# A change to a kernel

A Trainium2 kernel in raw Bass for eight cores. Each change is traced through the code before it is run; then its result is given, and at the end why.

## The inputs

From the reference program:

~~~python
kernel_name = 'mk_seq_postln_d1_jaxref_r8_d8bcbc'
_drawn_inputs = setup_inputs
def setup_inputs(seed: int=0):
    np.random.seed(seed)
    _w = jnp.asarray
    def _L0_attn_setup():
        import jax, jax.numpy as jnp
        import numpy as np
        NUM_HEADS = 16
        key = jax.random.key(seed)
        ks = jax.random.split(key, 5)
        B, S, D = (2, 256, 128)
        q = jax.random.normal(ks[0], (B, S, D), dtype=jnp.float32)
        k = jax.random.normal(ks[1], (B, S, D), dtype=jnp.float32)
        v = jax.random.normal(ks[2], (B, S, D), dtype=jnp.float32)
        in_w = jax.random.normal(ks[3], (3 * D, D), dtype=jnp.float32) * 0.02
        qkv_bias = jnp.zeros((3 * D,), dtype=jnp.float32)
        out_w = jax.random.normal(ks[4], (D, D), dtype=jnp.float32) * 0.02
        out_b = jnp.zeros((D,), dtype=jnp.float32)
        return {'q': q, 'k': k, 'v': v, 'in_w': in_w, 'qkv_bias': qkv_bias, 'out_w': out_w, 'out_b': out_b}
    _L0_attn_in = _L0_attn_setup()
    def _L0_ffn_setup():
        import jax, jax.numpy as jnp
        import numpy as np
        DIM = 128
        HIDDEN = 384
        SCALE = 1.0 / 127.0
        def _dequant(w_int, dtype):
            return w_int.astype(dtype) * jnp.asarray(SCALE, dtype)
        key = jax.random.key(seed)
        k_x, k_g, k_u, k_d = jax.random.split(key, 4)
        x = jax.random.normal(k_x, (4, 256, DIM), dtype=jnp.float32)
        w_gate = jax.random.randint(k_g, (HIDDEN, DIM), -127, 128, dtype=jnp.int32)
        w_up = jax.random.randint(k_u, (HIDDEN, DIM), -127, 128, dtype=jnp.int32)
        w_down = jax.random.randint(k_d, (DIM, HIDDEN), -127, 128, dtype=jnp.int32)
        return {'x': x, 'w_gate': w_gate, 'w_up': w_up, 'w_down': w_down}
    _L0_ffn_in = _L0_ffn_setup()
    _d = {'L0_attn_q': _L0_attn_in['q'], 'L0_attn_k': _L0_attn_in['k'], 'L0_attn_v': _L0_attn_in['v'], 'L0_attn_in_w': _L0_attn_in['in_w'], 'L0_attn_qkv_bias': _L0_attn_in['qkv_bias'], 'L0_attn_out_w': _L0_attn_in['out_w'], 'L0_attn_out_b': _L0_attn_in['out_b'], 'L0_ffn_w_gate': _L0_ffn_in['w_gate'], 'L0_ffn_w_up': _L0_ffn_in['w_up'], 'L0_ffn_w_down': _L0_ffn_in['w_down']}
    _x0 = _d['L0_attn_q']
    _d['L0_attn_q'] = jax.random.normal(jax.random.fold_in(jax.random.key(seed), 1), (8, 512, 128), dtype=_x0.dtype)
    del _x0
    return _d
def setup_inputs(seed=0):
    import zlib
    import numpy as np
    out = dict(_drawn_inputs(seed))
    spreads = {'L0_attn_qkv_bias': (0.0, 0.1), 'L0_attn_out_b': (0.0, 0.1)}
    factors = {'L0_attn_in_w': 8.0}
    for name, (base, spread) in spreads.items():
        noise = np.random.default_rng([zlib.crc32(name.encode()), seed]).standard_normal(out[name].shape)
        drawn = base * np.exp(spread * noise) if base else spread * noise
        out[name] = jnp.asarray(drawn.astype(out[name].dtype))
    for name, factor in factors.items():
        out[name] = (out[name] * factor).astype(out[name].dtype)
    return out
~~~

## The kernel

This version passes the check below. Parts that the changes do not touch are left out, as marked.

~~~python
from contextlib import ExitStack
import numpy as np
import concourse.bass as bass
from concourse import mybir
from concourse.bass_utils import run_bass_kernel_spmd
ALU = mybir.AluOpType
ACT = mybir.ActivationFunctionType
AX = mybir.AxisListType
F32 = mybir.dt.float32
BF16 = mybir.dt.bfloat16
I32 = mybir.dt.int32
NCORES = 8
P = 128
S = 512
D = 128
H = 16
HD = D // H
HID = 384
C = HID // P
J = 4
G = H // J
HALVES = 2
HALF = S // HALVES
NT = HALF // P
KT = S // P
UNITS = HALVES * G
TILES = NT * J
PAIRS = H // 2
SLOTS = 8
# ... lines 30 to 60 stand in the diff
    out_rows = out.rearrange("(h t p) d -> h p t d", h=HALVES, p=P)
    with ExitStack() as ctx:
        def sb(name, shape, dt=F32):
            return ctx.enter_context(nc.sbuf_tensor(name, shape, dt))
        def sem(name):
            return ctx.enter_context(nc.semaphore(name))
# ... lines 67 to 79 stand in the diff
        k_stack = sb("k_stack", [P, PAIRS, S], BF16)
        warm = sb("warm", [P, S], BF16)
        primer = sb("primer", [P, 5])
        v_rows = sb("v_rows", [P, KT, P])
        v_ones = sb("v_ones", [P, G, KT, J, OROWS])
        neg_max = sb("neg_max", [P, 2, 2, TILES // 2])
        ident_bf = sb("ident_bf", [P, P], BF16)
# ... lines 87 to 94 left out
        xT_biased = sb("xT_biased", [P, HALF])
        y1_sum = sb("y1_sum", [P, NT, P])
        x1, result = (sb(name, [P, HALVES, NT, P]) for name in ("x1", "result"))
        norm1, norm2 = ([sb(f"{name}{k}", [P, HALVES, NT, *width]) for name, width in
                         (("stats", (6,)), ("mean_var", (2,)), ("rstd", ()), ("var_eps", ()))] for k in (1, 2))
        x1T = sb("x1T", [P, HALVES, HALF])
        silu, hidden = (sb(name, [P, C, HALF]) for name in ("silu", "hidden"))
        last_silu, last_hidden = (sb(name, [P, NT, HID]) for name in ("last_silu", "last_hidden"))
        ps_a = ctx.enter_context(nc.psum_tensor("ps_a", [P, BANKS, S], F32))
        ps_b = ctx.enter_context(nc.psum_tensor("ps_b", [P, BANKS, S], F32))
# ... lines 105 to 111 stand in the diff
        q_made, k_made, v_made = sem("q_made"), sem("k_made"), sem("v_made")
        q_first, k_first = sem("q_first"), sem("k_first")
        q_rested, k_rested = sem("q_rested"), sem("k_rested")
        q_second, k_second = sem("q_second"), sem("k_second")
# ... lines 116 to 123 stand in the diff
        v_kept, v_filled = sem("v_kept"), sem("v_filled")
        w_scaled, x_bias_added = sem("w_scaled"), sem("x_bias_added")
        a_scored, a_reduced = sem("a_scored"), sem("a_reduced")
        max_split, shift_turned, shift_kept = sem("max_split"), sem("shift_turned"), sem("shift_kept")
        ident_made, spread_set = sem("ident_made"), sem("spread_set")
        b_scored, exp_done, pv_done = sem("b_scored"), sem("exp_done"), sem("pv_done")
        o_kept, o_turned, recip_made, o_rows_made = sem("o_kept"), sem("o_turned"), sem("recip_made"), sem("o_rows_made")
        rows_turned, rows_kept, out_made = sem("rows_turned"), sem("rows_kept"), sem("out_made")
        stats1, stats2, mv1, mv2 = sem("stats1"), sem("stats2"), sem("mv1"), sem("mv2")
        var1, var2, rstd1, rstd2 = sem("var1"), sem("var2"), sem("rstd1"), sem("rstd2")
        rows_biased, y1_added = sem("rows_biased"), sem("y1_added")
        std2 = sem("std2")
        last_kept = sem("last_kept")
        x1_made, x1T_made, x1T_kept = sem("x1_made"), sem("x1T_made"), sem("x1T_kept")
        gate_made, up_made, silu_done = sem("gate_made"), sem("up_made"), sem("silu_done")
        last_gates, last_ups, last_silu_done = sem("last_gates"), sem("last_ups"), sem("last_silu_done")
        last_hidden_done, last_down = sem("last_hidden_done"), sem("last_down")
        hidden_done, down_made = sem("hidden_done"), sem("down_made")
        result_made, last_result_made, stored = sem("result_made"), sem("last_result_made"), sem("stored")
# ... lines 143 to 147 left out
        def b_bank(m):
            if m in A_BANKS:
                return ps_a[:, A_BANKS[m], :]
            return ps_b[:, (m if m < WIDE_FROM + BANKS else m - WIDE_FROM - BANKS - len(A_BANKS)) % BANKS, :]
        def b_bank_free(m):
            if m in A_BANKS:
                return a_reduced, UNITS * TILES - BANKS + A_BANKS[m]
# ... lines 155 to 160 stand in the diff
            return min(UNITS * TILES, LEAD + m + min(m, GROWTH))
        block = ctx.enter_context(nc.Block())
# ... lines 163 to 194 stand in the diff
                fill_q(1, 2 * g)
                fill_q(1, 2 * g + 1)
                fill_shift(g + 2)
            fill_shift(2 * G - 2)
            fill_shift(2 * G - 1)
            sp.wait_ge(result_made, NT)
            sp.dma_start(out_rows[0], result[:, 0, :, :]).then_inc(stored, 16)
            for t in range(NT):
                sp.wait_ge(last_result_made, t + 1)
                sp.dma_start(out_rows[1][:, t, :], result[:, 1, t, :]).then_inc(stored, 16)
            sp.wait_ge(stored, 16 * (1 + NT))
        @block.tensor
        def _(pe):
            pe.wait_ge(warm_set, 1)
            def keep_warm_in(bank, count):
                for _ in range(count):
                    pe.matmul(bank, warm[:, 0:P], warm[:, :], start=True, stop=True)
            keep_warm_in(ps_a[:, 0, :], 8)
# ... lines 213 to 260 stand in the diff
                p, hh = head(g, j)
                rows = slice(HEAD_ROWS * hh, HEAD_ROWS * (hh + 1))
                if u in DIRECT:
                    if b < 2:
# ... lines 265 to 274 stand in the diff
                        last = pe.matmul(b_bank(m)[:, HALF * i:HALF * (i + 1)], k_stack[rows, p, k0:k0 + P],
                                         q_stack[rows, half, g, j // 2, :], start=True, stop=True)
                else:
                    t = kp
                    for kt in range(KT):
                        last = pe.matmul(b_bank(m)[:, P * kt:P * (kt + 1)], k_stack[rows, p, P * kt:P * (kt + 1)],
                                         q_stack[rows, half, g, j // 2, P * t:P * (t + 1)], start=True, stop=True)
                last.then_inc(b_scored, 1)
            def weigh_values(u, kt):
                half, g = place(u)
                kp, i = divmod(kt, 2)
                if i == 0:
                    pe.wait_ge(exp_done, TILES * u + J * (kp + 1))
# ... lines 288 to 294 stand in the diff
                    last = pe.matmul(ps_o[OROWS * j:OROWS * (j + 1), 0:HALF], v_ones[:, g, kt, j, :],
# ... lines 296 to 304 stand in the diff
                                         start=True, stop=True)
                else:
                    last = pe.matmul(ps_m[0:SHIFT_ROWS, 0:P], max_parts[:, u % 2, :, :, :]
                                     .rearrange("p h c n -> p (h c n)"), ident_bf[:, :], start=True, stop=True)
                last.then_inc(shift_turned, 1)
            def weigh_last(t):
                half, g = place(UNITS - 1)
                pe.wait_ge(exp_done, TILES * (UNITS - 1) + J * (t + 1))
                pe.wait_ge(*((last_kept, t) if t else (o_kept, UNITS - 1)))
                for kt in range(KT):
                    for j in range(J):
                        last = pe.matmul(ps_o[OROWS * j:OROWS * (j + 1), 0:P], v_ones[:, g, kt, j, :],
                                         probs[:, (UNITS - 1) % 2, t, j, P * kt:P * (kt + 1)],
                                         start=(kt == 0), stop=(kt == KT - 1))
                last.then_inc(pv_done, 1)
            def turn_outputs(u, free):
                pe.wait_ge(o_kept, u + 1)
                pe.wait_ge(*free)
                for t in range(NT):
                    last = pe.transpose(ps_m[:, t * P:(t + 1) * P], o_raw[:, u % 2, t * P:(t + 1) * P], ident)
                last.then_inc(o_turned, 1)
            def turn_last(t, free):
                pe.wait_ge(last_kept, t + 1)
                pe.wait_ge(*free)
                pe.transpose(ps_m[:, t * P:(t + 1) * P], o_raw[:, (UNITS - 1) % 2, t * P:(t + 1) * P], ident
                             ).then_inc(o_turned, 1)
            def turn_last_rows(t):
                pe.wait_ge(o_rows_made, UNITS + t)
                pe.transpose(ps_m[:, t * P:(t + 1) * P], o_rows[:, 1, t, :], ident).then_inc(rows_turned, 1)
            def turn_rows(free):
                pe.wait_ge(o_rows_made, G)
                pe.wait_ge(*free)
                for t in range(NT):
                    last = pe.transpose(ps_m[:, t * P:(t + 1) * P], o_rows[:, 0, t, :], ident)
                last.then_inc(rows_turned, 1)
            def project_out():
                pe.wait_ge(rows_kept, 1)
                pe.wait_ge(a_reduced, UNITS * TILES)
                for t in range(NT):
                    last = pe.matmul(y1[0][t], oT[:, 0, t * P:(t + 1) * P], later[:, WO:WO + P], start=True, stop=True)
# ... lines 345 to 353 left out
            def turn_x1(free):
                pe.wait_ge(x1_made, NT)
                pe.wait_ge(*free)
                for t in range(NT):
                    last = pe.transpose(ps_m[:, t * P:(t + 1) * P], x1[:, 0, t, :], ident)
# ... lines 359 to 385 left out
            def down(t, c):
                pe.wait_ge(hidden_done, c + 1)
                last = pe.matmul(y2[0][t], hidden[:, c, t * P:(t + 1) * P], w_ffn[:, 2, c * P:(c + 1) * P],
                                 start=False, stop=(c == C - 1))
                if (t, c) == (NT - 1, C - 1):
                    last.then_inc(down_made, 1)
# ... lines 392 to 394 left out
            def down_last(t, c):
                pe.wait_ge(last_hidden_done, t + 1)
                last = pe.matmul(y2[1][t], last_hidden[:, t, c * P:(c + 1) * P], w_ffn[:, 2, c * P:(c + 1) * P],
                                 start=False, stop=(c == C - 1))
                if c == C - 1:
# ... lines 400 to 414 stand in the diff
                    score_a(n)
                    if (m, i) == FIRST_SHIFT_AT:
                        turn_shift(1, (shift_filled[0], 2))
                if m == WIDE_FROM - 1:
# ... lines 419 to 425 stand in the diff
                        weigh_values(u - 1, kt)
                if s == SHIFT_AT and u >= 1:
                    turn_shift(u + 1, (shift_kept, 1) if u == 1 else (o_rows_made, u - 1))
# ... lines 429 to 501 left out
                down_last(1, c)
        @block.scalar
        def _(act):
# ... lines 505 to 537 stand in the diff
            def exponential(m):
                u, b = divmod(m, TILES)
                kp, j = divmod(b, J)
# ... lines 541 to 545 left out
            def keep_shift_rows(u, hh):
                half, g = place(u)
                row = HEAD_ROWS * hh
                act.wait_ge(shift_turned, u + 1)
                act.copy(q_stack[row:row + SHIFT_SLOTS, half, g, :, :].rearrange("c j s -> c (j s)"),
                         ps_m[row:row + SHIFT_SLOTS, :]).then_inc(shift_filled[u], 1)
            def keep_shift(u):
# ... lines 553 to 555 left out
                act.copy(shift_parts[:, u % 2, :], ps_m[0:SHIFT_ROWS, 0:P]).then_inc(shift_kept, 1)
            def keep_outputs(u):
# ... lines 558 to 560 left out
                act.copy(o_raw[:, u % 2, :], ps_o[:, 0:HALF]).then_inc(o_kept, 1)
            def keep_rows():
                act.wait_ge(rows_turned, 1)
                act.copy(oT[:, 0, :], ps_m[:, 0:HALF]).then_inc(rows_kept, 1)
            def gate_silu(c):
                act.wait_ge(up_made, c + 1)
                act.activation(silu[:, c, :], ffn_banks[c][:, 0:HALF], ACT.Silu).then_inc(silu_done, 1)
            def keep_x1T(t):
                act.wait_ge(x1T_made, 2 + t)
                cols = slice(P * t, P * (t + 1))
                act.copy(x1T[:, 1, cols], ps_m[:, cols]).then_inc(x1T_kept, 1)
# ... lines 572 to 582 stand in the diff
                    keep_outputs(u - 1)
                if (u, s) == (G + 1, 3):
                    keep_rows()
# ... lines 586 to 594 left out
            for t in range(NT):
                act.wait_ge(mv2, NT + t + 1)
                act.activation(norm2[3][:, 1, t:t + 1], norm2[1][:, 1, t, 1:2], ACT.Sqrt, bias=eps[:, 0:1]).then_inc(std2, 1)
        @block.vector
        def _(dve):
            dve.memset(warm[:, :].bitcast(F32), 0.0).then_inc(warm_set, 1)
            for parts, word in ((q_parts, 0.0), (k_parts, TWO_ONES)):
# ... lines 602 to 636 stand in the diff
                                  negate=True).then_inc(a_reduced, 1)
            def sums_inverse(u):
                dve.wait_ge(o_turned, u + 1)
                turned = ps_m[:, 0:HALF].rearrange("p (t j r) -> p t j r", t=NT, j=J)
                dve.reciprocal(recip[:, u % 2, :, :], turned[:, :, :, HD]).then_inc(recip_made, 1)
            def finish_heads(u):
                half, g = place(u)
                turned = ps_m[:, 0:HALF].rearrange("p (t j r) -> p t j r", t=NT, j=J)
                dve.wait_ge(recip_made, u + 1)
                dve.tensor_tensor(o_rows[:, half, :, J * HD * g:J * HD * (g + 1)]
                                  .rearrange("p t (j d) -> p t j d", j=J), turned[:, :, :, 0:HD],
                                  recip[:, u % 2, :, :].rearrange("p t (j o) -> p t j o", o=1)
                                  .to_broadcast([P, NT, J, HD]), ALU.mult).then_inc(o_rows_made, 1)
            def keep_shift(u):
                dve.wait_ge(shift_turned, u + 1)
                dve.wait_ge(shift_filled[u - 2], 16)
                dve.tensor_copy(shift_parts[:, u % 2, :], ps_m[0:SHIFT_ROWS, 0:P]).then_inc(shift_kept, 1)
            def keep_outputs(u):
                dve.wait_ge(pv_done, 2 * u + 2)
                dve.wait_ge(o_turned, u - 1)
                dve.tensor_copy(o_raw[:, u % 2, :], ps_o[:, 0:HALF]).then_inc(o_kept, 1)
            def keep_x1T():
                dve.wait_ge(x1T_made, 1)
                dve.tensor_copy(x1T[:, 0, :], ps_m[:, 0:HALF]).then_inc(x1T_kept, 1)
            def add_rows(t):
                dve.wait_ge(out_made, 1)
                dve.wait_ge(rows_biased, 1)
                dve.tensor_tensor(y1_sum[:, t, :], y1[0][t], x_rows_biased[:, t, :], ALU.add).then_inc(y1_added, 1)
# ... lines 665 to 670 left out
            def normalize(half, t, dst, y, norm, rstd_ready, done):
                _, mean_var, rstd, _ = norm
# ... lines 673 to 678 left out
            def keep_last(t):
                dve.wait_ge(pv_done, 2 * UNITS - 1 + t)
                dve.wait_ge(o_turned, UNITS - 2)
                dve.tensor_copy(o_raw[:, (UNITS - 1) % 2, t * P:(t + 1) * P], ps_o[:, 0:P]).then_inc(last_kept, 1)
            def last_sums_inverse(t):
                dve.wait_ge(o_turned, UNITS + t)
                turned = ps_m[:, t * P:(t + 1) * P].rearrange("p (j r) -> p j r", j=J)
                dve.reciprocal(recip[:, (UNITS - 1) % 2, t, :], turned[:, :, HD]).then_inc(recip_made, 1)
            def finish_last(t):
                turned = ps_m[:, t * P:(t + 1) * P].rearrange("p (j r) -> p j r", j=J)
                dve.wait_ge(recip_made, UNITS + t)
                dve.tensor_tensor(o_rows[:, 1, t, J * HD * (G - 1):J * HD * G].rearrange("p (j d) -> p j d", j=J),
                                  turned[:, :, 0:HD],
                                  recip[:, (UNITS - 1) % 2, t, :].rearrange("p (j o) -> p j o", o=1)
                                  .to_broadcast([P, J, HD]), ALU.mult).then_inc(o_rows_made, 1)
            def keep_rows(t):
                dve.wait_ge(rows_turned, 2 + t)
                cols = slice(t * P, (t + 1) * P)
                dve.tensor_copy(oT[:, 1, cols], ps_m[:, cols]).then_inc(rows_kept, 1)
            def hidden_product(c):
                dve.wait_ge(silu_done, c + 1)
                dve.tensor_tensor(hidden[:, c, :], silu[:, c, :], ffn_banks[c][:, HALF:2 * HALF], ALU.mult
                                  ).then_inc(hidden_done, 1)
            def last_product(t):
                dve.wait_ge(last_silu_done, t + 1)
                dve.wait_ge(last_ups, C * (t + 1))
                dve.tensor_tensor(last_hidden[:, t, :], last_silu[:, t, :], up_banks[t][:, 0:HID], ALU.mult
# ... lines 706 to 713 stand in the diff
                    sums_inverse(u - 1)
                for n in range(scored_by(m), scored_by(m + 1)):
                    maxima(n)
                if s == FINISH_AT and u >= 1:
                    finish_heads(u - 1)
            keep_shift(UNITS - 1)
# ... lines 720 to 773 left out
        @block.gpsimd
        def _(pool):
            pool.memset(v_ones[:, :, :, :, :], 1.0).then_inc(ones_set, 1)
# ... lines 777 to 801 stand in the diff
                    high, low = spread[:, :, :, 0], spread[:, :, :, 1]
                else:
                    high, low = max_parts[:, u % 2, :, 0, :], max_parts[:, u % 2, :, 1, :]
                pool.wait_ge(a_reduced, TILES * (u + 1))
                if u >= 2:
                    pool.wait_ge(shift_turned, u - 1)
                pool.tensor_copy(high, neg_max[:, u % 2, :, :]).then_inc(max_split, 1)
                pool.wait_ge(max_split, 2 * u + 1)
                pool.tensor_tensor(low, neg_max[:, u % 2, :, :], high, ALU.subtract).then_inc(max_split, 1)
            def inverse_deviation(half, t, norm, mv_done, var_ready, ready):
                _, mean_var, rstd, var_eps = norm
                pool.wait_ge(mv_done, NT * half + t + 1)
                pool.tensor_tensor(var_eps[:, half, t:t + 1], mean_var[:, half, t, 1:2], eps[:, 0:1], ALU.add
                                   ).then_inc(var_ready, 1)
                pool.wait_ge(var_ready, NT * half + t + 1)
                pool.tensor_tensor(rstd[:, half, t:t + 1], var_eps[:, half, t:t + 1], minus_half[:, 0:1], ALU.pow
# ... lines 818 to 824 stand in the diff
                    inverse_deviation(half, t, norm1, mv1, var1, rstd1)
            for t in range(NT):
                inverse_deviation(0, t, norm2, mv2, var2, rstd2)
    return nc
def kernel(L0_attn_q, L0_attn_k, L0_attn_v, L0_attn_in_w, L0_attn_qkv_bias, L0_attn_out_w, L0_attn_out_b,
# ... lines 830 to 853 stand in the diff
                    [x[c, 0:HALF].reshape(NT, P, D).transpose(1, 0, 2), bias_row], axis=1))} for c in range(NCORES)]
    res = run_bass_kernel_spmd(build_program(), in_maps, core_ids=list(range(NCORES)))
    return np.stack([res.results[c]["out"] for c in range(NCORES)])
~~~

## The check

Each version is built for the chip and then run in the instruction-level simulator with its race detector on. The run must end, and the outputs must be finite and agree with the reference within bounds. A version can fail by a data race, a semaphore race, a deadlock, NaN or inf, wrong values, a read of memory that it has not written, or a refusal by the build. The simulator fills memory that was never written with NaN and refuses most reads of bytes that still belong to an earlier tile.

## Change 1, to the kernel above

~~~diff
--- before.py
+++ after.py
@@ -30,31 +30,29 @@
 SHIFT_SLOTS = 2
 WIDE_FROM = (UNITS - 2) * TILES
 A_BANKS = {WIDE_FROM + 3: 1, WIDE_FROM + 4: 2}
-Q_PART, K_PART = (0, 0, 0, 1, 1, 2), (0, 1, 2, 0, 1, 0)
 Q_SLOT, K_SLOT = (2, 5, 7), (2, 3, 4)
-PARTS = 3
 HEAD_ROWS = HD * SLOTS
 SHIFT_ROWS = 2 * TILES
 OROWS = 32
 BANKS = 3
-LEAD, GROWTH = 11, 6
+LEAD, GROWTH = 14, 3
 DIRECT = (0,)
-SPREAD_AT, FILL, FILL_STEPS = 9, 1, (2, 2, 2, 1, 1, 1, 1)
-FIRST_SHIFT_AT = (3, 1)
+SPREAD_AT, FILL_STEPS, VALUE_STEPS = 10, (0, 0, 0, 1, 1, 1, 1), (0, 2, 2)
+FIRST_SHIFT_AT = (2, 0)
 SHIFT_AT, KEEP_SHIFT_AT, LAST_SHIFT_AT = 2, 1, 1
 KEEP_AT, TURN_AT, FINISH_AT = 3, 6, 7
 EPS = 1e-5
 WEIGHT_SCALE = 1.0 / 127.0
 SCORE_SCALE = 1.0 / float(HD) ** 0.5
 TWO_ONES = float(np.uint32(0x3F803F80).view(np.float32))
-WQ, WK, BIAS_Q, BIAS_K, ONES, FIRST = 0, P, 2 * P, 2 * P + 1, 2 * P + 2, 2 * P + 3
+DIRECT_UNITS = 2
+WQ, WK, BIAS_Q, BIAS_K, MASK, FIRST = 0, P, 2 * P, 2 * P + 1, 2 * P + 2, 2 * P + 2 + 2 * DIRECT_UNITS
 WV, WO, V_BIAS, IDENT, O_BIAS, LATER = 0, P, 2 * P, 3 * P, 4 * P, 4 * P + 1
 def build_program():
     nc = bass.Bass("TRN2", target_bir_lowering=False)
     first_in = nc.dram_tensor("first_in", [P, FIRST], F32, kind="ExternalInput").ap()
     xT_in = nc.dram_tensor("xT_in", [P, S], F32, kind="ExternalInput").ap()
     later_in = nc.dram_tensor("later_in", [P, LATER], F32, kind="ExternalInput").ap()
-    pick_in = nc.dram_tensor("pick_in", [P, 2, 2, PARTS, P], BF16, kind="ExternalInput").ap()
     rows_in = nc.dram_tensor("rows_in", [P, NT + 1, P], F32, kind="ExternalInput").ap()
     ffn_in = nc.dram_tensor("ffn_in", [P, 3, HID], I32, kind="ExternalInput").ap()
     out = nc.dram_tensor("out", [S, D], F32, kind="ExternalOutput").ap()
@@ -67,13 +65,14 @@
         first = sb("first", [P, FIRST])
         xT = sb("xT", [P, S])
         later = sb("later", [P, LATER])
-        pick = sb("pick", [P, 2, 2, PARTS, P], BF16)
         w_int = sb("w_int", [P, 3, HID], I32)
         w_ffn = sb("w_ffn", [P, 3, HID])
         eps = sb("eps", [P, NT])
         minus_half = sb("minus_half", [P, NT])
         x_rows = sb("x_rows", [P, NT + 1, P])
         x_rows_biased = sb("x_rows_biased", [P, NT, P])
+        q_full, k_full = sb("q_full", [P, S]), sb("k_full", [P, S])
+        q_masked = sb("q_masked", [P, DIRECT_UNITS, 2, HALF])
         q_rest, k_rest = sb("q_rest", [P, S]), sb("k_rest", [P, S])
         q_parts, k_parts = sb("q_parts", [P, SLOTS, S], BF16), sb("k_parts", [P, SLOTS, S], BF16)
         q_stack = sb("q_stack", [P, HALVES, G, 2, HALF], BF16)
@@ -105,7 +104,7 @@
         ps_o = ctx.enter_context(nc.psum_tensor("ps_o", [P, S], F32))
         ps_m = ctx.enter_context(nc.psum_tensor("ps_m", [P, S], F32))
         first_loaded, xT_loaded, later_loaded = sem("first_loaded"), sem("xT_loaded"), sem("later_loaded")
-        pick_loaded, rows_loaded = sem("pick_loaded"), sem("rows_loaded")
+        rows_loaded = sem("rows_loaded")
         ffn_loaded = sem("ffn_loaded")
         warm_set = sem("warm_set")
         slots_set, ones_set, const_set = sem("slots_set"), sem("ones_set"), sem("const_set")
@@ -116,8 +115,8 @@
         q_split, k_split = sem("q_split"), sem("k_split")
         q_late_split, q_late_repeated = sem("q_late_split"), sem("q_late_repeated")
         q_repeated, k_repeated = sem("q_repeated"), sem("k_repeated")
-        q_picked, k_picked = sem("q_picked"), sem("k_picked")
-        q_stacked, k_stacked = sem("q_stacked"), [sem(f"k_stacked{p}") for p in range(2)]
+        q_kept, k_kept = sem("q_kept"), sem("k_kept")
+        masked = [[sem(f"masked{u}_{hh}") for hh in range(2)] for u in range(DIRECT_UNITS)]
         q_filled = [[sem(f"q_filled{half}_{p}") for p in range(PAIRS)] for half in range(HALVES)]
         k_filled = [sem(f"k_filled{p}") for p in range(PAIRS)]
         shift_filled = [sem(f"shift_filled{u}") for u in range(UNITS)]
@@ -155,6 +154,12 @@
             return exp_done, m - BANKS + 1 - (len(A_BANKS) if WIDE_FROM + BANKS < m < WIDE_FROM + 2 * BANKS + len(A_BANKS) else 0)
         def place(u):
             return divmod(u, G)
+        def tile_head(u, a):
+            t, j = divmod(a, J)
+            return t, (0, 2, 1, 3)[j] if u < DIRECT_UNITS else j
+        def pair_rows(p):
+            start = HALF // 4 * (p % 2) + 2 * HD * (p // 2)
+            return slice(start, start + 2 * HD)
         def head(g, j):
             return (J * g + j) // 2, j % 2
         def scored_by(m):
@@ -163,32 +168,37 @@
         @block.sync
         def _(sp):
             sp.dma_start(first[:, :], first_in).then_inc(first_loaded, 16)
-            sp.dma_start(pick[:, :, :, :, :], pick_in).then_inc(pick_loaded, 16)
             sp.dma_start(later[:, :], later_in).then_inc(later_loaded, 16)
             sp.dma_start(w_int[:, :, :], ffn_in).then_inc(ffn_loaded, 16)
             sp.dma_start(x_rows[:, :, :], rows_in).then_inc(rows_loaded, 16)
             def fill_q(half, p):
                 sp.dma_start(q_stack[:, half, p // 2, p % 2, :],
-                             q_parts[2 * HD * p:2 * HD * (p + 1), :, HALF * half:HALF * (half + 1)]
+                             q_parts[pair_rows(p), :, HALF * half:HALF * (half + 1)]
                              ).then_inc(q_filled[half][p], 16)
             def fill_k(p):
-                sp.dma_start(k_stack[:, p, :], k_parts[2 * HD * p:2 * HD * (p + 1), :, :]).then_inc(k_filled[p], 16)
+                sp.dma_start(k_stack[:, p, :], k_parts[pair_rows(p), :, :]).then_inc(k_filled[p], 16)
             def fill_shift(u):
                 half, g = place(u)
                 sp.wait_ge(shift_kept, u)
                 sp.dma_start(q_stack[0:P:HEAD_ROWS // 2, half, g, :, :].rearrange("c j s -> c (j s)"),
                              shift_parts[:, u % 2, :]).then_inc(shift_filled[u], 16)
             sp.wait_ge(slots_set, 2)
-            for p in range(2, PAIRS):
-                if p == 2:
-                    sp.wait_ge(k_repeated, 2)
-                    sp.wait_ge(k_split, 2)
+            sp.wait_ge(q_repeated, 2)
+            sp.wait_ge(q_split, 1)
+            fill_q(0, 0)
+            fill_q(0, 1)
+            sp.wait_ge(k_repeated, 2)
+            sp.wait_ge(k_split, 2)
+            fill_k(0)
+            fill_k(1)
+            for p in (4, 5, 2, 3, 6):
                 fill_k(p)
-                if p == 2:
-                    sp.wait_ge(q_repeated, 2)
-                    sp.wait_ge(q_split, 1)
                 fill_q(0, p)
+            for p in (2, 3):
+                sp.wait_ge(q_filled[0][p], 16)
             fill_shift(1)
+            fill_k(7)
+            fill_q(0, 7)
             sp.wait_ge(q_late_repeated, 2)
             sp.wait_ge(q_late_split, 1)
             for g in range(G):
@@ -213,48 +223,40 @@
             pe.wait_ge(first_loaded, 16)
             pe.wait_ge(xT_loaded, 16)
             cols = [slice(HALF * n, HALF * (n + 1)) for n in range(2)]
+            pe.matmul(ps_b[:, 2, 0:HALF], first[:, WQ:WQ + P], xT[:, cols[0]], start=True, stop=True).then_inc(q_made, 1)
             for n in range(2):
                 pe.matmul(ps_b[:, n, 0:HALF], first[:, WK:WK + P], xT[:, cols[n]], start=True, stop=True
                           ).then_inc(k_made, 1)
-            for n, bank in enumerate((ps_b[:, 2, :], ps_o)):
-                pe.matmul(bank[:, 0:HALF], first[:, WQ:WQ + P], xT[:, cols[n]], start=True, stop=True
-                          ).then_inc(q_made, 1)
-            pe.wait_ge(pick_loaded, 16)
-            for part, ready in enumerate((k_first, k_second, k_split)):
-                pe.wait_ge(ready, 2)
-                for p in range(2):
-                    last = pe.matmul(ps_a[:, 2 * p, :], pick[:, 1, p, part, :], k_parts[:, K_SLOT[part], :],
-                                     start=(part == 0), stop=(part == PARTS - 1))
-            last.then_inc(k_picked, 1)
-            for ready in (q_first, q_second, q_split):
-                pe.wait_ge(ready, 1)
-            for p in range(2):
-                for part in range(PARTS):
-                    last = pe.matmul(ps_a[:, 1, cols[p]], pick[:, 0, p, part, :],
-                                     q_parts[:, Q_SLOT[part], cols[0]],
-                                     start=(part == 0), stop=(part == PARTS - 1))
-            last.then_inc(q_picked, 1)
-            pe.wait_ge(later_loaded, 16)
-            for t in range(KT):
-                last = pe.matmul(ps_m[:, t * P:(t + 1) * P], xT[:, t * P:(t + 1) * P], later[:, WV:WV + P],
-                                 start=True, stop=True)
-            last.then_inc(v_made, 1)
+            pe.matmul(ps_o[:, 0:HALF], first[:, WQ:WQ + P], xT[:, cols[1]], start=True, stop=True).then_inc(q_made, 1)
+            def project_values(t):
+                pe.wait_ge(later_loaded, 16)
+                if t == 0:
+                    pe.wait_ge(q_kept, 2)
+                pe.matmul(ps_o[:, t * P:(t + 1) * P], xT[:, t * P:(t + 1) * P], later[:, WV:WV + P], start=True, stop=True
+                          ).then_inc(v_made, 1)
             def score_a(n):
                 u, a = divmod(n, TILES)
-                (half, g), (t, j) = place(u), divmod(a, J)
+                (half, g), (t, j) = place(u), tile_head(u, a)
                 p, hh = head(g, j)
                 rows = slice(HEAD_ROWS * hh, HEAD_ROWS * (hh + 1))
-                if n < BANKS:
-                    pe.wait_ge(k_stacked[p], 1)
-                    pe.wait_ge(q_stacked, 1)
-                elif u > 0 and t == 0 and j % 2 == 0:
+                if u < DIRECT_UNITS:
+                    if t == 0 and j < 2:
+                        pe.wait_ge(masked[u][hh], 1)
+                    if n == 0:
+                        pe.wait_ge(k_kept, 2)
+                elif t == 0 and j % 2 == 0:
                     pe.wait_ge(q_filled[half][p], 16)
                     if half == 0:
                         pe.wait_ge(k_filled[p], 16)
                 if n >= BANKS:
                     pe.wait_ge(a_reduced, n - BANKS + 1)
-                pe.matmul(ps_a[:, n % BANKS, :], q_stack[rows, half, g, j // 2, P * t:P * (t + 1)],
-                          k_stack[rows, p, :], start=True, stop=True).then_inc(a_scored, 1)
+                if u < DIRECT_UNITS:
+                    rows = slice(HEAD_ROWS * (j // 2), HEAD_ROWS * (j // 2 + 1))
+                    pe.matmul(ps_a[:, n % BANKS, :], q_masked[rows, u, hh, P * t:P * (t + 1)], k_full[rows, :],
+                              start=True, stop=True).then_inc(a_scored, 1)
+                else:
+                    pe.matmul(ps_a[:, n % BANKS, :], q_stack[rows, half, g, j // 2, P * t:P * (t + 1)],
+                              k_stack[rows, p, :], start=True, stop=True).then_inc(a_scored, 1)
             def score_b(m):
                 u, b = divmod(m, TILES)
                 (half, g), (kp, j) = place(u), divmod(b, J)
@@ -265,10 +267,12 @@
                         pe.wait_ge(shift_filled[u], hh + 1)
                 elif b == 0:
                     pe.wait_ge(shift_filled[u], 16)
+                if u < DIRECT_UNITS and b in (0, 2):
+                    pe.wait_ge(k_filled[p], 16)
                 if m >= BANKS:
                     pe.wait_ge(*b_bank_free(m))
                 else:
-                    pe.wait_ge(*((k_rested, 1), (k_rested, 2), (q_rested, 1))[m])
+                    pe.wait_ge(*((k_kept, 1), (k_kept, 2), (q_kept, 1))[m])
                 if u < UNITS - 1:
                     for i in range(2):
                         k0 = P * (2 * kp + i)
@@ -288,7 +292,7 @@
                 if kt == 0:
                     pe.wait_ge(v_filled, g + 1)
                     if u == 0:
-                        pe.wait_ge(q_rested, 2)
+                        pe.wait_ge(v_kept, 1)
                     else:
                         pe.wait_ge(o_kept, u)
                 for j in range(J):
@@ -296,9 +300,10 @@
                                      probs[:, u % 2, kp, j, HALF * i:HALF * (i + 1)], start=(kt == 0), stop=(kt == KT - 1))
                 if i == 1:
                     last.then_inc(pv_done, 1)
-            def turn_shift(u, free):
+            def turn_shift(u, free=None):
                 pe.wait_ge(max_split, 2 * u + 2)
-                pe.wait_ge(*free)
+                if free:
+                    pe.wait_ge(*free)
                 if u in DIRECT:
                     for n in range(TILES // 2):
                         last = pe.matmul(ps_m[:, P * n:P * (n + 1)], max_spread[:, n, :], ident_bf[:, :],
@@ -400,15 +405,9 @@
                     last.then_inc(last_down, 1)
             for n in range(LEAD):
                 score_a(n)
-                if n == 0:
-                    pe.wait_ge(q_rested, 1)
-                if n < LEAD - 1:
-                    keep_warm_in(ps_b[:, BANKS - 1, :], 1 if n else 2)
                 if n == SPREAD_AT:
                     pe.wait_ge(ident_made, 1)
-                    turn_shift(0, (v_kept, 1))
-            keep_warm_in(ps_b[:, BANKS - 1, :], FILL)
-            pe.wait_ge(q_rested, 2)
+                    turn_shift(0)
             for m in range(WIDE_FROM):
                 u, s = divmod(m, TILES)
                 for i, n in enumerate(range(scored_by(m), scored_by(m + 1))):
@@ -419,7 +418,11 @@
                     for kt in (0, 1):
                         weigh_values(u, kt)
                 score_b(m)
-                if m < len(FILL_STEPS):
+                if m < len(VALUE_STEPS):
+                    for t in range(sum(VALUE_STEPS[:m]), sum(VALUE_STEPS[:m + 1])):
+                        project_values(t)
+                if m < len(FILL_STEPS) and FILL_STEPS[m]:
+                    pe.wait_ge(v_kept, 1)
                     keep_warm_in(ps_o[:, :], FILL_STEPS[m])
                 if s == 0 and u >= 1:
                     for kt in (0, 1):
@@ -505,33 +508,47 @@
             act.dma_start(xT[:, :], xT_in).then_inc(xT_loaded, 16)
             act.wait_ge(warm_set, 1)
             act.activation(primer[:, 4:5], warm[:, 0:1], ACT.Exp)
-            def first_part(made, n, dst, bank, bias, done):
-                act.wait_ge(made, n + 1)
-                act.activation(dst, bank[:, 0:HALF], ACT.Identity, bias=bias).then_inc(done, 1)
+            def keep_q(n, bank):
+                act.wait_ge(q_made, n + 1)
+                act.activation(q_full[:, cols[n]], bank[:, 0:HALF], ACT.Identity, bias=bias_q).then_inc(q_kept, 1)
+            def first_part(kept, n, full, parts, done):
+                act.wait_ge(kept, n + 1)
+                act.copy(parts[:, 2, cols[n]], full[:, cols[n]]).then_inc(done, 1)
             def second_part(rested, n, dst, src, done):
                 act.wait_ge(rested, n + 1)
                 act.copy(dst, src).then_inc(done, 1)
+            def mask_q(u, hh):
+                act.mul(q_masked[:, u, hh, :], q_full[:, cols[0]], first[:, MASK + 2 * u + hh:MASK + 2 * u + hh + 1]
+                        ).then_inc(masked[u][hh], 1)
             cols = [slice(HALF * n, HALF * (n + 1)) for n in range(2)]
-            bias_q, bias_k = first[:, BIAS_Q:BIAS_Q + 1], first[:, BIAS_K:BIAS_K + 1]
+            bias_q = first[:, BIAS_Q:BIAS_Q + 1]
+            keep_q(0, ps_b[:, 2, :])
+            first_part(q_kept, 0, q_full, q_parts, q_first)
+            mask_q(0, 1)
             for n in range(2):
-                first_part(k_made, n, k_parts[:, K_SLOT[0], cols[n]], ps_b[:, n, :], bias_k, k_first)
-            first_part(q_made, 0, q_parts[:, Q_SLOT[0], cols[0]], ps_b[:, 2, :], bias_q, q_first)
-            for n in range(2):
-                second_part(k_rested, n, k_parts[:, K_SLOT[1], cols[n]], k_rest[:, cols[n]], k_second)
+                first_part(k_kept, n, k_full, k_parts, k_first)
+            second_part(k_rested, 0, k_parts[:, K_SLOT[1], cols[0]], k_rest[:, cols[0]], k_second)
             second_part(q_rested, 0, q_parts[:, Q_SLOT[1], cols[0]], q_rest[:, cols[0]], q_second)
-            first_part(q_made, 1, q_parts[:, Q_SLOT[0], cols[1]], ps_o, bias_q, q_first)
-            act.wait_ge(k_picked, 1)
-            act.activation(k_stack[:, 0, :], ps_a[:, 0, :], ACT.Identity, bias=first[:, ONES:ONES + 1]
-                           ).then_inc(k_stacked[0], 1)
-            act.wait_ge(q_picked, 1)
-            act.copy(q_stack[:, 0, 0, :, :].rearrange("p j s -> p (j s)"), ps_a[:, 1, :]).then_inc(q_stacked, 1)
-            act.wait_ge(v_made, 1)
-            act.copy(v_rows[:, :, :].rearrange("p t n -> p (t n)"), ps_m[:, :]).then_inc(v_kept, 1)
-            second_part(q_rested, 1, q_parts[:, Q_SLOT[1], cols[1]], q_rest[:, cols[1]], q_second)
-            act.copy(q_parts[:, 3:5, cols[1]], q_parts[:, 2:3, cols[1]].to_broadcast([P, 2, HALF])
-                     ).then_inc(q_late_repeated, 1)
-            act.wait_ge(q_second, 2)
-            act.copy(q_parts[:, 6, cols[1]], q_parts[:, 5, cols[1]]).then_inc(q_late_repeated, 1)
+            second_part(k_rested, 1, k_parts[:, K_SLOT[1], cols[1]], k_rest[:, cols[1]], k_second)
+            act.copy(q_parts[:, 3:5, cols[0]], q_parts[:, 2:3, cols[0]].to_broadcast([P, 2, HALF])).then_inc(q_repeated, 1)
+            act.wait_ge(q_second, 1)
+            act.copy(q_parts[:, 6, cols[0]], q_parts[:, 5, cols[0]]).then_inc(q_repeated, 1)
+            act.copy(k_parts[:, 5:8:2, :], k_parts[:, 2:3, :].to_broadcast([P, 2, S])).then_inc(k_repeated, 1)
+            act.wait_ge(k_second, 2)
+            act.copy(k_parts[:, 6, :], k_parts[:, 3, :]).then_inc(k_repeated, 1)
+            for hh in range(2):
+                mask_q(1, hh)
+            keep_q(1, ps_o)
+            first_part(q_kept, 1, q_full, q_parts, q_first)
+            def keep_values():
+                act.wait_ge(v_made, KT)
+                act.copy(v_rows[:, :, :].rearrange("p t n -> p (t n)"), ps_o[:, :]).then_inc(v_kept, 1)
+            def repeat_late_q():
+                second_part(q_rested, 1, q_parts[:, Q_SLOT[1], cols[1]], q_rest[:, cols[1]], q_second)
+                act.copy(q_parts[:, 3:5, cols[1]], q_parts[:, 2:3, cols[1]].to_broadcast([P, 2, HALF])
+                         ).then_inc(q_late_repeated, 1)
+                act.wait_ge(q_second, 2)
+                act.copy(q_parts[:, 6, cols[1]], q_parts[:, 5, cols[1]]).then_inc(q_late_repeated, 1)
             act.wait_ge(ffn_loaded, 16)
             for w, scale in enumerate((WEIGHT_SCALE, WEIGHT_SCALE, WEIGHT_SCALE)):
                 act.mul(w_ffn[:, w, :], w_int[:, w, :], scale).then_inc(w_scaled, 1)
@@ -572,11 +589,17 @@
             def last_gate_silu(t):
                 act.wait_ge(last_gates, C * (t + 1))
                 act.activation(last_silu[:, t, :], gate_banks[t][:, 0:HID], ACT.Silu).then_inc(last_silu_done, 1)
+            for p in range(2):
+                act.wait_ge(q_filled[0][p], 16)
             for hh in range(2):
                 keep_shift_rows(0, hh)
             for m in range(UNITS * TILES):
                 u, s = divmod(m, TILES)
                 exponential(m)
+                if m + 1 == len(VALUE_STEPS):
+                    keep_values()
+                if m == KEEP_AT:
+                    repeat_late_q()
                 if s == KEEP_SHIFT_AT and u <= G + 1:
                     keep_shift(u + 1)
                 if s == KEEP_AT and 1 <= u <= G + 1:
@@ -602,35 +625,20 @@
                 dve.memset(parts[:, 0:SHIFT_SLOTS, :].rearrange("p c s -> p (c s)").bitcast(F32), word
                            ).then_inc(slots_set, 1)
             cols = [slice(HALF * n, HALF * (n + 1)) for n in range(2)]
-            bias_q, bias_k = first[:, BIAS_Q:BIAS_Q + 1], first[:, BIAS_K:BIAS_K + 1]
-            def rest(part_made, n, rest_of, bank, bias, parts, done):
-                dve.wait_ge(part_made, n + 1)
-                dve.scalar_tensor_tensor(out=rest_of[:, cols[n]], in0=bank[:, 0:HALF], scalar=bias,
-                                         in1=parts[:, 2, cols[n]], op0=ALU.add, op1=ALU.subtract).then_inc(done, 1)
-            def third_part(rested, second_made, n, rest_of, second, third, done):
-                dve.wait_ge(rested, n + 1)
-                dve.wait_ge(second_made, n + 1)
-                dve.tensor_tensor(third[:, cols[n]], rest_of[:, cols[n]], second[:, cols[n]], ALU.subtract
-                                  ).then_inc(done, 1)
-            def repeat(parts, to, part, columns, done):
-                dve.tensor_copy(parts[:, to, columns], parts[:, part:part + 1, columns]
-                                .to_broadcast(parts[:, to, columns].shape)).then_inc(done, 1)
+            bias_k = first[:, BIAS_K:BIAS_K + 1]
+            dve.wait_ge(q_kept, 1)
+            dve.tensor_scalar(q_masked[:, 0, 0, :], q_full[:, cols[0]], first[:, MASK:MASK + 1], None, ALU.mult
+                              ).then_inc(masked[0][0], 1)
             for n in range(2):
-                rest(k_first, n, k_rest, ps_b[:, n, :], bias_k, k_parts, k_rested)
-            rest(q_first, 0, q_rest, ps_b[:, 2, :], bias_q, q_parts, q_rested)
+                dve.wait_ge(k_made, n + 1)
+                dve.tensor_scalar(k_full[:, cols[n]], ps_b[:, n, 0:HALF], bias_k, None, ALU.add).then_inc(k_kept, 1)
             for n in range(2):
-                third_part(k_rested, k_second, n, k_rest, k_parts[:, K_SLOT[1], :], k_parts[:, K_SLOT[2], :], k_split)
-            third_part(q_rested, q_second, 0, q_rest, q_parts[:, Q_SLOT[1], :], q_parts[:, Q_SLOT[2], :], q_split)
-            repeat(k_parts, slice(5, 8, 2), 2, slice(0, S), k_repeated)
-            repeat(k_parts, slice(6, 7), 3, slice(0, S), k_repeated)
-            dve.wait_ge(k_picked, 1)
-            dve.tensor_scalar(k_stack[:, 1, :], ps_a[:, 2, :], first[:, ONES:ONES + 1], None, ALU.add
-                              ).then_inc(k_stacked[1], 1)
-            repeat(q_parts, slice(3, 5), 2, cols[0], q_repeated)
-            repeat(q_parts, slice(6, 7), 5, cols[0], q_repeated)
+                dve.wait_ge(k_first, n + 1)
+                dve.tensor_tensor(k_rest[:, cols[n]], k_full[:, cols[n]], k_parts[:, 2, cols[n]], ALU.subtract
+                                  ).then_inc(k_rested, 1)
             def maxima(n):
                 u, a = divmod(n, TILES)
-                t, j = divmod(a, J)
+                t, j = tile_head(u, a)
                 dve.wait_ge(a_scored, n + 1)
                 at = NT * (j // 2) + t
                 dve.tensor_reduce(neg_max[:, u % 2, j % 2, at:at + 1], ps_a[:, n % BANKS, :], AX.X, ALU.max,
@@ -706,8 +714,6 @@
                                   ).then_inc(last_hidden_done, 1)
             for n in range(LEAD):
                 maxima(n)
-                if n == 0:
-                    rest(q_first, 1, q_rest, ps_o, bias_q, q_parts, q_rested)
             for m in range(WIDE_FROM):
                 u, s = divmod(m, TILES)
                 if s == FINISH_AT and u >= 1:
@@ -777,25 +783,21 @@
             pool.memset(minus_half[:, :], -0.5).then_inc(const_set, 1)
             pool.memset(eps[:, :], EPS).then_inc(const_set, 1)
             pool.memset(max_spread[:, :, :].rearrange("p n r -> p (n r)").bitcast(F32), 0.0).then_inc(spread_set, 1)
-            pool.wait_ge(q_rested, 2)
-            pool.wait_ge(q_second, 2)
-            pool.tensor_tensor(q_parts[:, Q_SLOT[2], HALF:2 * HALF], q_rest[:, HALF:2 * HALF], q_parts[:, Q_SLOT[1], HALF:2 * HALF],
-                               ALU.subtract).then_inc(q_late_split, 1)
+            cols = [slice(HALF * n, HALF * (n + 1)) for n in range(2)]
+            def rest_of_q(n):
+                pool.wait_ge(q_first, n + 1)
+                pool.tensor_tensor(q_rest[:, cols[n]], q_full[:, cols[n]], q_parts[:, 2, cols[n]], ALU.subtract
+                                   ).then_inc(q_rested, 1)
+            def third_part(second_made, n, rest, parts, slots, done):
+                pool.wait_ge(second_made, n + 1)
+                pool.tensor_tensor(parts[:, slots[2], cols[n]], rest[:, cols[n]], parts[:, slots[1], cols[n]], ALU.subtract
+                                   ).then_inc(done, 1)
+            rest_of_q(0)
+            third_part(k_second, 0, k_rest, k_parts, K_SLOT, k_split)
+            third_part(q_second, 0, q_rest, q_parts, Q_SLOT, q_split)
+            third_part(k_second, 1, k_rest, k_parts, K_SLOT, k_split)
             pool.wait_ge(later_loaded, 16)
             pool.tensor_copy(ident_bf[:, :], ident).then_inc(ident_made, 1)
-            pool.wait_ge(v_kept, 1)
-            pool.wait_ge(ones_set, 1)
-            for g in range(G):
-                cols = slice(J * HD * g, J * HD * (g + 1))
-                bias = later[:, V_BIAS:V_BIAS + P][:, cols].rearrange("p (o j d) -> p o j d", o=1, j=J)
-                pool.tensor_tensor(v_ones[:, g, :, :, 0:HD], v_rows[:, :, cols].rearrange("p t (j d) -> p t j d", j=J),
-                                   bias.to_broadcast([P, KT, J, HD]), ALU.add).then_inc(v_filled, 1)
-            pool.wait_ge(xT_loaded, 16)
-            pool.tensor_scalar(xT_biased[:, :], xT[:, HALF:2 * HALF], later[:, O_BIAS:O_BIAS + 1], 1.0, ALU.add, ALU.mult
-                               ).then_inc(x_bias_added, 1)
-            pool.wait_ge(rows_loaded, 16)
-            pool.tensor_tensor(x_rows_biased[:, :, :], x_rows[:, 0:NT, :],
-                               x_rows[:, NT:NT + 1, :].to_broadcast([P, NT, P]), ALU.add).then_inc(rows_biased, 1)
             def split_maxima(u):
                 if u in DIRECT:
                     spread = max_spread[:, :, :].rearrange("p n (h r) -> p h n r", h=2)
@@ -818,7 +820,24 @@
                                    ).then_inc(ready, 1)
             pool.wait_ge(const_set, 2)
             pool.wait_ge(spread_set, 1)
-            for u in range(UNITS):
+            split_maxima(0)
+            rest_of_q(1)
+            split_maxima(1)
+            pool.wait_ge(v_kept, 1)
+            pool.wait_ge(ones_set, 1)
+            for g in range(G):
+                head_cols = slice(J * HD * g, J * HD * (g + 1))
+                bias = later[:, V_BIAS:V_BIAS + P][:, head_cols].rearrange("p (o j d) -> p o j d", o=1, j=J)
+                pool.tensor_tensor(v_ones[:, g, :, :, 0:HD], v_rows[:, :, head_cols].rearrange("p t (j d) -> p t j d", j=J),
+                                   bias.to_broadcast([P, KT, J, HD]), ALU.add).then_inc(v_filled, 1)
+            third_part(q_second, 1, q_rest, q_parts, Q_SLOT, q_late_split)
+            pool.wait_ge(xT_loaded, 16)
+            pool.tensor_scalar(xT_biased[:, :], xT[:, HALF:2 * HALF], later[:, O_BIAS:O_BIAS + 1], 1.0, ALU.add, ALU.mult
+                               ).then_inc(x_bias_added, 1)
+            pool.wait_ge(rows_loaded, 16)
+            pool.tensor_tensor(x_rows_biased[:, :, :], x_rows[:, 0:NT, :],
+                               x_rows[:, NT:NT + 1, :].to_broadcast([P, NT, P]), ALU.add).then_inc(rows_biased, 1)
+            for u in range(2, UNITS):
                 split_maxima(u)
             for half in range(HALVES):
                 for t in range(NT):
@@ -830,24 +849,20 @@
            L0_ffn_w_gate, L0_ffn_w_up, L0_ffn_w_down):
     x = np.asarray(L0_attn_q)
     in_w, qkv_bias = np.asarray(L0_attn_in_w), np.asarray(L0_attn_qkv_bias)
-    ones = np.zeros((2, HD, SLOTS), np.float32)
-    ones[:, :, 0:SHIFT_SLOTS] = 1.0
-    pick = np.zeros((H, HD, 2, 2, PARTS, 2, HD, SLOTS), mybir.dt.np(BF16))
-    for p in range(2):
+    order = np.arange(D).reshape(G, 2, 2 * HD).transpose(1, 0, 2).reshape(D)
+    mask = np.zeros((2, G, 2, HD, DIRECT_UNITS, 2), np.float32)
+    for u in range(DIRECT_UNITS):
         for hh in range(2):
-            for d in range(HD):
-                for slot in range(SLOTS - SHIFT_SLOTS):
-                    for w, part in enumerate((Q_PART[slot], K_PART[slot])):
-                        pick[2 * p + hh, d, w, p, part, hh, d, SHIFT_SLOTS + slot] = 1.0
-    first = np.concatenate([in_w[0:D].T, in_w[D:2 * D].T, qkv_bias[0:D, None], qkv_bias[D:2 * D, None],
-                            ones.reshape(P, 1)], axis=1)
+            mask[:, u, hh, :, u, hh] = 1.0
+    first = np.concatenate([in_w[0:D][order].T, in_w[D:2 * D][order].T, qkv_bias[0:D][order][:, None],
+                            qkv_bias[D:2 * D][order][:, None], mask.reshape(P, 2 * DIRECT_UNITS)], axis=1)
     later = np.concatenate([
         in_w[2 * D:].T, np.asarray(L0_attn_out_w).T, np.broadcast_to(qkv_bias[2 * D:], (P, D)),
         np.eye(P, dtype=np.float32), np.asarray(L0_attn_out_b)[:, None]], axis=1)
     w_down = np.asarray(L0_ffn_w_down).T.reshape(C, P, D).transpose(1, 0, 2).reshape(P, HID)
     ffn = np.stack([np.asarray(L0_ffn_w_gate).T, np.asarray(L0_ffn_w_up).T, w_down], axis=1)
     shared = {"first_in": np.ascontiguousarray(first), "later_in": np.ascontiguousarray(later),
-              "ffn_in": np.ascontiguousarray(ffn), "pick_in": pick.reshape(P, 2, 2, PARTS, P)}
+              "ffn_in": np.ascontiguousarray(ffn)}
     bias_row = np.broadcast_to(np.asarray(L0_attn_out_b), (P, 1, D))
     in_maps = [{**shared, "xT_in": np.ascontiguousarray(x[c].T),
                 "rows_in": np.ascontiguousarray(np.concatenate(
~~~

### Trace

1. Hunks in order.
 - Constants: LEAD 14, GROWTH 3, SPREAD_AT 10, FIRST_SHIFT_AT (2,0), VALUE_STEPS; `first` gets mask columns.
 - Buffers: `pick` goes; `q_full`, `k_full`, `q_masked` come.
 - Semaphores: picked/stacked go; `q_kept`, `k_kept`, `masked` come.
 - Helpers: `tile_head`, `pair_rows`.
 - SP: all pairs filled by DMA, in a new order.
 - PE: projections reordered, V moved to `ps_o`, units 0 and 1 scored from fp32 masks, new waits in `score_b`.
 - ACT, DVE, Pool: the splitting work is redistributed; V and the late Q move into ACT's loop; Pool's preparation moves behind two `split_maxima`.
 - Host: rows of wq and wk permuted, masks built.

2. Layout. `order` puts original row 32g+16a+x at row 64a+16g+x. `pair_rows(p)` starts at 64*(p%2)+16*(p//2); with p=2g+a this is the same row. p=0: 0; p=3: 80; p=7: 112. Biases take the same order, and Q and K share it. V is not permuted. `mask` has 2*4*2*8=128 rows and 4 columns; 258+4=262 equals FIRST. Column 2u+hh is one for g=u, that hh and both a. `score_a` takes rows 64*(j//2), which picks a, so exactly one head survives. Operands [64,128] and [64,512] start at partition 0 or 64, legal row positions, output one bank.

3. Tile order. For u<2, j runs 0,2,1,3. Both `score_a` and `maxima` use `tile_head`, so `at` and `j % 2` match. Waits on `masked[u][hh]` fall at j=0 and j=1; j=2 follows j=0 on the same mask and j=3 follows j=1.

4. Do two row tiles meet in one bank? Tiles n and n+3 share `ps_a[n % 3]`, and tile n+3 waits for `a_reduced` n+1, so the first has been read. Closed.

5. ACT start. `keep_q(0)` follows `q_made` 1, and PE waited for `first_loaded`, so bias and mask are present. `first_part` waits for `q_kept` 1 before reading `q_full`; `mask_q(0,1)` comes behind that wait. Is the own write of slot 2 safe to repeat into 3:5? `second_part(q_rested, 0)` waited for Pool, which waited for `q_first` 1. Slot 6 has `q_second` 1. For K, `k_rested` 2 implies DVE saw `k_first` 2, and `k_second` 2 precedes slot 6. Each same-engine read is covered.

6. DVE waits for `q_kept` 1, masks, then makes `k_full` from `ps_b` banks 0 and 1; its own read of `k_full` is behind `k_first`, which ACT raises only after `k_kept`. Pool's `rest_of_q(0)` waits for `q_first`; `third_part` reads its own `q_rest` behind `q_second`, which ACT raised after `q_rested`. Slots: Q 2,3,4=q1, 5,6=q2, 7=q3; K 2,5,7=k1, 3,6=k2, 4=k3. These give the six products.

7. Is each counter from one producer? `q_kept` ACT, `k_kept` DVE, `q_rested` Pool, `k_rested` DVE, `q_repeated` and `k_repeated` ACT, `k_split` and `q_split` Pool; `masked[0][0]` DVE, the other three ACT. No wait can be met by rival increments.

8. Removed waits on `q_rested` in PE. `score_b` m=0,1 overwrite the K banks behind `k_kept` 1 and 2, m=2 overwrites bank 2 behind `q_kept` 1. `ps_o` held Q's second half; `project_values(0)` waits for `q_kept` 2. ACT reads all of `ps_o` at `v_made` 4, and PE's next writes, the fills at m=3..6, wait for `v_kept` 1. Values 0,1 go at m=1 and 2,3 at m=2, so all four exist. `ps_m` no longer holds V, so `turn_shift(0)` needs no predecessor; `turn_shift(1)` waits for `shift_filled[0]` 2.

9. SP fills. Pairs 0 and 1 of Q go after `q_repeated` 2, `q_split` 1; K after its own. ACT waits for `q_filled[0][0]` and `[1]` before writing shift rows 0:2 and 64:66, so the DMA's zeros do not land later. Unit 1 is not scored from `q_stack`, so does `fill_shift(1)` race with the fills? SP waits for `q_filled[0][2]` and `[3]` first. `score_b` reads unit 1 after `shift_filled[1]` 16, and K after the new `k_filled[p]` wait at b=0 and b=2. For units 2 and 3, `score_a` waits for both fills, and shift writing follows through reduced maxima. Pair 7, queued behind `fill_shift(1)`, is waited for at unit 3.

10. Cycle hunt. `scored_by`: 14,16,18,20,21 for m=0..4, then 17+m. At n=10, PE waits for `max_split` 2: `score_a(10)` already required `a_reduced` 8, and the rest of Pool's chain needs early ACT and DVE work and the load of `later`. At m=1, tile 16 needs pair 4, which SP queues before any shift wait. At m=2, i=0, tile 18 requires `a_reduced` 16; Pool runs `rest_of_q(1)` (needs `q_first` 2, raised before ACT's exponentials) and `split_maxima(1)` before its `v_kept` wait. ACT does exponentials 0 and 1, keeps shift 1, then exponential 2 and V; PE scores m=2 and projects 2,3 without needing V kept. At m=3, `v_kept` arrives after exponential 2. Tile 24 is scored at m=7; SP's wait for `shift_kept` 1 was met at ACT m=1. `repeat_late_q` after exponential 3 needs `q_rested` 2, already done, and Pool's late third part follows it. No loop.

11. With a longer lead, could `neg_max` be overwritten? Unit 2 writes half 0 from n=16; its `a_scored` comes from PE after the `max_split` 2 wait at n=10. Unit 3 begins at n=24, after `turn_shift(1)` waited for 4 at m=2. Ordered. Unit 1's split uses `max_parts` half 1, unit 2 half 0, with `shift_turned` waits from u=2.

12. Operands and space. `act.mul` with a [P,1] scale: ACTIVATE takes its scale as a per-partition pointer, as the Trainium skill's page on ScalarE activation LUTs states; whether this builder wrapper takes it is not printed. DVE's pointer multiply is the form the removed code used with add. Pool touches only SBUF. SBUF grows about 5 KiB (8192+12 added, 3072 removed) and the printed buffers sum far under the limit. Semaphores: six out, six in. Maxima from fp32 scores differ from split-bf16 scores by rounding only, and a shift common to a row cancels in the softmax.

13. Weighing. No step ended in a fault. The riskiest new access is `fill_shift(1)` writing `q_stack` rows that pair fills 2 and 3 also write, closed by `sp.wait_ge(q_filled[0][p], 16)`. The next is V in `ps_o`, closed by `pe.wait_ge(q_kept, 2)` and `pe.wait_ge(v_kept, 1)`. The version is expected to pass, with some doubt left for lines not printed.

Verdict before the run: it passes the check (chance of passing: 88 in 100).

### Result

The version passed the check.

## Why change 1 passed

A near version deadlocked:

~~~text
DeadlockException: Deadlock detected!
simulate(): machine quiescent with 5 timeline(s) still parked — deadlock:
  Core 0: ACT waits for PE, PE waits for ACT.
  Core 0: ACT is stuck at I-894 (EventSemaphore, just before kernel.py:570): shift_turned (Sem169) is 1 and must be >= 2. PE I-265 (Matmult, kernel.py:309) would add 1, but comes 52 instructions after I-213, where PE is stuck; 5 more instructions would add to it.
  Core 0: PE is stuck at I-213 (EventSemaphore, just before kernel.py:276): exp_done (Sem174) is 2 and must be >= 3. ACT I-897 (Activation, kernel.py:558) would add 1, but comes 3 instructions after I-894, where ACT is stuck; 61 more instructions would add to it.
[cut]
~~~

From that version to this one:

~~~diff
--- before.py
+++ after.py
@@ -36,8 +36,8 @@
 OROWS = 32
 BANKS = 3
-LEAD, GROWTH = 16, 2
+LEAD, GROWTH = 14, 3
 DIRECT = (0,)
-SPREAD_AT, FILL_STEPS, VALUE_STEPS = 12, (0, 0, 0, 1, 1, 1, 1), (2, 2)
-FIRST_SHIFT_AT = (3, 1)
+SPREAD_AT, FILL_STEPS, VALUE_STEPS = 10, (0, 0, 0, 1, 1, 1, 1), (0, 2, 2)
+FIRST_SHIFT_AT = (2, 0)
 SHIFT_AT, KEEP_SHIFT_AT, LAST_SHIFT_AT = 2, 1, 1
 KEEP_AT, TURN_AT, FINISH_AT = 3, 6, 7
@@ -155,4 +155,7 @@
         def place(u):
             return divmod(u, G)
+        def tile_head(u, a):
+            t, j = divmod(a, J)
+            return t, (0, 2, 1, 3)[j] if u < DIRECT_UNITS else j
         def pair_rows(p):
             start = HALF // 4 * (p % 2) + 2 * HD * (p // 2)
@@ -234,5 +237,5 @@
             def score_a(n):
                 u, a = divmod(n, TILES)
-                (half, g), (t, j) = place(u), divmod(a, J)
+                (half, g), (t, j) = place(u), tile_head(u, a)
                 p, hh = head(g, j)
                 rows = slice(HEAD_ROWS * hh, HEAD_ROWS * (hh + 1))
@@ -636,5 +639,5 @@
             def maxima(n):
                 u, a = divmod(n, TILES)
-                t, j = divmod(a, J)
+                t, j = tile_head(u, a)
                 dve.wait_ge(a_scored, n + 1)
                 at = NT * (j // 2) + t
@@ -820,5 +823,4 @@
             split_maxima(0)
             rest_of_q(1)
-            third_part(q_second, 1, q_rest, q_parts, Q_SLOT, q_late_split)
             split_maxima(1)
             pool.wait_ge(v_kept, 1)
@@ -829,4 +831,5 @@
                 pool.tensor_tensor(v_ones[:, g, :, :, 0:HD], v_rows[:, :, head_cols].rearrange("p t (j d) -> p t j d", j=J),
                                    bias.to_broadcast([P, KT, J, HD]), ALU.add).then_inc(v_filled, 1)
+            third_part(q_second, 1, q_rest, q_parts, Q_SLOT, q_late_split)
             pool.wait_ge(xT_loaded, 16)
             pool.tensor_scalar(xT_biased[:, :], xT[:, HALF:2 * HALF], later[:, O_BIAS:O_BIAS + 1], 1.0, ALU.add, ALU.mult
~~~

PE issues unit 1's shift only at `if (m, i) == FIRST_SHIFT_AT:`, inside a loop over the tiles from `scored_by(m)` to `scored_by(m + 1)`. That pair of indices must occur in the loop. With `LEAD, GROWTH = 14, 3` the bounds for m=2 are 18 and 20, so i is 0 or 1, and `FIRST_SHIFT_AT = (2, 0)` is met after tile 18.

The near version had `LEAD, GROWTH = 16, 2` with `FIRST_SHIFT_AT = (3, 1)`. Its bounds for m=3 are 21 and 22: one tile, i=0 only. The comparison is never true, so `turn_shift(1)` is never emitted.

The message agrees. ACT, in `keep_shift(1)` after exponentials 0 and 1, needs `shift_turned` 2 and finds 1, from `turn_shift(0)`. PE runs on to `score_b(5)`, which needs `exp_done` 5-3+1 = 3 and finds 2. The next increment, I-265, is likely `turn_shift(2)`, due at m=10. With the 5 further ones that makes six, units 2 to 7, so unit 1's is missing.

The deciding rule comes from the code: an equality test on loop indices emits nothing when the loop does not reach them. In this version the other waits on this path are met by earlier work: `max_split` 4 needs `a_reduced` 16, which tile 18 already demanded, and `q_first` 2, which ACT raises before its exponentials.

The near version also held a second cycle, which the printed part of the message does not name. Its Pool ran `third_part(q_second, 1, ...)` before `split_maxima(1)`, and ACT raises `q_second` 2 only in `repeat_late_q`, after exponential 3 and so behind `keep_shift(1)`. Even an emitted `turn_shift(1)` would have waited there for `max_split` 4, so, with ACT's order as it is, that third part also had to leave its place ahead of `split_maxima(1)`; this version puts it behind the V work.

The trace in hindsight. The forecast was right. Step 10 decided it: it listed the bounds 14, 16, 18, 20, 21, placed the second shift at "m=2, i=0" beside tile 18, and followed ACT through `keep_shift(1)` and PE through the V projections. Those numbers recount correctly. It also placed `split_maxima(1)` before Pool's `v_kept` wait and Pool's late third part after `repeat_late_q`, which excludes the second cycle. The closing step named other accesses as riskiest, but the emission point was covered.

Step 12 left open whether `act.mul` takes a per-partition scale; the pass settles that for this builder and simulator, not for a run on the chip (not run). The lines left out, named as the remaining doubt, caused no failure in this run.

To carry over. When a change retunes loop bounds such as `LEAD` and `GROWTH` together with a position tested by equality, compute the bounds at that position and confirm that the inner index exists, because a missed match silently drops the instruction that another engine waits for.
